# A change to a kernel

A Trainium2 kernel in raw Bass. Each change is traced through the code before it is run; then its result is given, and at the end why.

## The inputs

From the reference program:

~~~python
kernel_name = 'mk_flamingo_gated_d2_seqx_r8_d09d7f'
~~~

The reference program's inputs, by name, type and shape:

~~~text
x: float32 [8, 128, 256]
ctx_2048: float32 [8, 128, 256]
mask_Bx1x2048_fk1: float32 [8, 1, 256]
g_xattn: float32 [2]
g_ffn: float32 [2]
L0_xattn_Wq: float32 [128, 128]
L0_xattn_bq: float32 [128]
L0_xattn_Wk: float32 [128, 128]
L0_xattn_bk: float32 [128]
L0_xattn_Wv: float32 [128, 128]
L0_xattn_bv: float32 [128]
L0_ffn_sim_matrix: float32 [256, 16]
L0_ffn_gates: float32 [16]
L0_ffn_q_proj: float32 [16, 256, 128]
L0_ffn_k_proj: float32 [16, 256, 128]
L0_ffn_v_proj: float32 [16, 256, 128]
L0_ffn_o_proj: float32 [16, 128, 256]
L1_xattn_w: float32 [256]
L1_xattn_u: float32 [256]
L1_ffn_wg: float32 [256, 8]
L1_ffn_W: float32 [8, 256, 256]
L1_ffn_b: float32 [8, 256]
~~~

## The kernel

This version passes the check below. Parts that the changes do not touch are left out, as marked.

~~~python
from contextlib import ExitStack
import concourse.bass as bass
from concourse import mybir
ALU = mybir.AluOpType
ACT = mybir.ActivationFunctionType
AX = mybir.AxisListType
F32 = mybir.dt.float32
F32R = mybir.dt.float32r
U32 = mybir.dt.uint32
P = 128
NH = 16
HD = P // NH
QUADS = NH // 4
# ... lines 14 to 17 left out
def head_of(quad, j):
    return 8 * (quad // 2) + 2 * j + quad % 2
class Tally:
    def __init__(self, sem):
        self.sem, self.n = sem, 0
    def step(self, instruction):
        instruction.then_inc(self.sem, 1)
        self.n += 1
        return self.n
class Bank:
    def __init__(self, psum):
        self.psum, self.reader = psum, None
    def take(self, engine, sem, value):
        if self.reader is not None:
            engine.wait_ge(*self.reader)
        self.reader = (sem, value)
        return self.psum
def flamingo_two_layers(nc, x, ctx, ctxT, mask, maskT, g_xattn, g_ffn, wqT, wkT, wvT, bq, bk, bv, sim, gates,
                        wqkv, wo, wkv_w, wkv_u, wg, w1T, b1, out):
    NB, _, T = x.shape
    CC = T // P
    NE = wqkv.shape[0]
    QKV = wqkv.shape[2]
# ... lines 41 to 45 left out
    with es:
        def sb(name, shape, dt=F32):
            return es.enter_context(nc.sbuf_tensor(name, shape, dt))
        def sem(name):
            return es.enter_context(nc.semaphore(name))
# ... lines 51 to 53 left out
        ctx_b = [sb(f"ctx_b{i}", [P, T]) for i in range(2)]
# ... lines 55 to 66 left out
        ones = sb("ones", [P, P])
        zeros = sb("zeros", [P, P])
        minus_half = sb("minus_half", [P, NE])
# ... lines 70 to 73 left out
        sel_q_hi, sel_q_lo, sel_k_hi, sel_k_lo = (
            arena[:, n * QUADS * P:(n + 1) * QUADS * P].rearrange("p (q n) -> p q n", q=QUADS) for n in range(4))
        sel_aux_q, sel_aux_k = (
            arena[:, (2 + n) * NB * P:(3 + n) * NB * P].rearrange("p (b n) -> p b n", b=NB) for n in range(2))
        q_stack0, q_stack1, q_stack_max, k_stack = (
            arena[:, (4 + n) * QUADS * T:(5 + n) * QUADS * T].rearrange("p (q t) -> p q t", q=QUADS)
            for n in range(4))
        q_stack = [q_stack0, q_stack1]
        sel_max = sb("sel_max", [2 * NH, QUADS, P], F32R)
# ... lines 83 to 86 left out
        aux_q, aux_k = sb("aux_q", [P, T], F32R), sb("aux_k", [P, T], F32R)
        bn6 = sb("bn6", [P, NB, 6])
        mv = sb("mv", [P, NB, 2])
        var_eps, rstd = sb("var_eps", [P, NB]), sb("rstd", [P, NB])
# ... lines 91 to 97 stand in the diff
        max_rows = sb("max_rows", [2 * NH, T], F32R)
        probs = sb("probs", [P, 8, CC, T])
        o_raw = sb("o_raw", [P, 2, T])
        o_den = sb("o_den", [P, CC, 2 * NH // 2])
        o_tok = sb("o_tok", [P, CC, P])
        bn6f, mvf = sb("bn6f", [P, 6]), sb("mvf", [P, 2])
        vef, rstdf = sb("vef", [P, 1]), sb("rstdf", [P, 1])
        xn_f = sb("xn_f", [P, T])
        sq_junk = sb("sq_junk", [P, T])
        nsq, rnorm = sb("nsq", [P, NB]), sb("rnorm", [P, NB])
        xT_hi, xT_lo = (sb(n, [P, NB, CC, P], F32R) for n in ("xT_hi", "xT_lo"))
        simn = sb("simn", [P, CC, NE])
        sim_sq = sb("sim_sq", [P, CC, NE])
        sim_r = sb("sim_r", [P, NE])
        sim_hi, sim_lo = sb("sim_hi", [P, CC, NE], F32R), sb("sim_lo", [P, CC, NE], F32R)
        sgate = sb("sgate", [P, NE])
        lg, gated, pos, fb = (sb(n, [P, NB, NE]) for n in ("lg", "gated", "pos", "fb"))
        top8, topi_f = sb("top8", [P, NB, 8]), sb("topi_f", [P, NB, 8])
        topi = sb("topi", [P, NB, 8], U32)
        inact, gmax, esum, ersum = (sb(n, [P, NB]) for n in ("inact", "gmax", "esum", "ersum"))
        w_e, w_et = sb("w_e", [P, NB, NE]), sb("w_et", [P, NB, NE])
        w_raw, w_hi, w_lo = ([sb(f"{n}{i}", [P, CC, QKV], d) for i in range(2)]
# ... lines 120 to 127 stand in the diff
        scr, pat, patT = sb("scr", [P, P]), sb("pat", [P, P]), sb("patT", [P, P])
        row_m, row_nm, row_s, row_r = (sb(n, [P, 1]) for n in ("row_m", "row_nm", "row_s", "row_r"))
        ao_hi, ao_lo = sb("ao_hi", [P, P], F32R), sb("ao_lo", [P, P], F32R)
        acc_odd = q_f
        w_full, u_full = sb("w_full", [P, CC, P]), sb("u_full", [P, CC, P])
        kn = ctx_b[0]
# ... lines 134 to 146 left out
        nm1, s1, r1 = sb("nm1", [P, 1]), sb("s1", [P, 1]), sb("r1", [P, 1])
        combT = sb("combT", [NE1, P])
        acc1 = k_f
        bank = [es.enter_context(nc.psum_tensor(f"bank{i}", [P, 512], F32)) for i in range(8)]
# ... lines 151 to 157 stand in the diff
        vef_ready, rstd_ready, xn_ready, qk_mm, v_mm = (
            sem(n) for n in ("vef_ready", "rstd_ready", "xn_ready", "qk_mm", "v_mm"))
        kf_ready, qk_split, v_ready, q_mm, k_mm, q_stacked, k_stacked = (
            sem(n) for n in ("kf_ready", "qk_split", "v_ready", "q_mm", "k_mm", "q_stacked", "k_stacked"))
        p1_done, p1_read, negmax_ready, max_T, max_copied, max_mm, q_max_ready = (
            sem(n) for n in ("p1_done", "p1_read", "negmax_ready", "max_T", "max_copied", "max_mm", "q_max_ready"))
        p2_done, exp_done, av_done, o_read, o_T, otok_ready, o_back, x1_ready = (
            sem(n) for n in ("p2_done", "exp_done", "av_done", "o_read", "o_T", "otok_ready", "o_back", "x1_ready"))
        ve2_ready, rstd2_ready, xn2_ready, xn2_T, xT_ready, sq_done = (
            sem(n) for n in ("ve2_ready", "rstd2_ready", "xn2_ready", "xn2_T", "xT_ready", "sq_done"))
        simsq_ready, simsum_mm, simsum_ready, simr_ready, sg_exp = (
            sem(n) for n in ("simsq_ready", "simsum_mm", "simsum_ready", "simr_ready", "sg_exp"))
        routed, nsq_ready, rnorm_ready, gated_ready, exp_w, lg_read = (
            sem(n) for n in ("routed", "nsq_ready", "rnorm_ready", "gated_ready", "exp_w", "lg_read"))
        whi_ready, wlo_ready, shi_ready, slo_ready, moe_mm, moe_read = (
            sem(n) for n in ("whi_ready", "wlo_ready", "shi_ready", "slo_ready", "moe_mm", "moe_read"))
        qk_T, qkT_ready, scored, scr_ready, pat_exp, pat_ready, pat_T, patT_ready, ao_mm, ao_ready = (
            sem(n) for n in ("qk_T", "qkT_ready", "scored", "scr_ready", "pat_exp", "pat_ready", "pat_T",
                             "patT_ready", "ao_mm", "ao_ready"))
        oproj_mm, oproj_read, ve3_ready, rstd3_ready, kn_ready, kn_T, kT_ready = (
            sem(n) for n in ("oproj_mm", "oproj_read", "ve3_ready", "rstd3_ready", "kn_ready", "kn_T", "kT_ready"))
        arg1_ready, e1_ready, arg2_ready, e2_ready, ev_ready, e2v_ready, y_ready, y_T, x3_ready = (
            sem(n) for n in ("arg1_ready", "e1_ready", "arg2_ready", "e2_ready", "ev_ready", "e2v_ready", "y_ready",
                             "y_T", "x3_ready"))
        ve4_ready, rstd4_ready, xn4_ready, xn4_T, x4_split, lg4_mm, nm4_ready, ex4_ready, comb_ready = (
            sem(n) for n in ("ve4_ready", "rstd4_ready", "xn4_ready", "xn4_T", "x4_split", "lg4_mm", "nm4_ready",
                             "ex4_ready", "comb_ready"))
        comb_T, combT_ready, bias_mm, acc4_ready, l1_mm, l1_read, xout_ready, wkv_used = (
            sem(n) for n in ("comb_T", "combT_ready", "bias_mm", "acc4_ready", "l1_mm", "l1_read", "xout_ready",
                             "wkv_used"))
# ... lines 188 to 201 stand in the diff
            if n % 2 == 0:
                k = n // 2
                return (o_hi[:, 2 * k:2 * k + 2, :], o_lo[:, 2 * k:2 * k + 2, :],
                        wo[2 * k:2 * k + 2].rearrange("e h c -> h e c"))
            c, k = divmod(n // 2, NE1 // 2)
# ... lines 207 to 211 left out
        def _(sp):
            def load_side(n):
                sp.dma_start(pairs(s_raw[n % 2][:]), side_part(n)[2]).then_inc(s_in[n % 2], 16)
            def load_expert(e):
                sp.dma_start(w_raw[e % 2][:], wqkv[e].rearrange("(c p) n -> p c n", p=P)).then_inc(w_in[e % 2], 16)
            sp.dma_start(x_sb[:], x.rearrange("b p t -> p b t")).then_inc(ld_x, 16)
            sp.dma_start(ctx_b[0][:], ctx[0]).then_inc(ctx_in[0], 16)
            for dst, src in ((wqT_sb, wqT), (wkT_sb, wkT), (wvT_sb, wvT)):
                sp.dma_start(dst[:], src).then_inc(ld_wts, 16)
            for dst, src in ((bq_sb, bq), (bk_sb, bk), (bv_sb, bv)):
                sp.dma_start(dst[:], src).then_inc(ld_wts, 16)
            sp.wait_ge(consts, 1)
            for s in range(4):
                sp.dma_start(mask8[32 * s:32 * s + NB, :], mask).then_inc(ld_mask8, 16)
            sp.dma_start(mask_bc[:], mask.partition_broadcast(P)).then_inc(ld_mask, 16)
            sp.dma_start(mask_col[:], maskT.rearrange("(c p) b -> p c b", p=P)).then_inc(ld_mask, 16)
            for dst, src in ((gx_sb[:], g_xattn.partition_broadcast(P)), (gf_sb[:], g_ffn.partition_broadcast(P)),
                             (gates_sb[:], gates.partition_broadcast(P)),
                             (sim_sb[:], sim.rearrange("(c p) e -> p c e", p=P))):
                sp.dma_start(dst, src).then_inc(ld_small, 16)
            sp.dma_start(ctx_b[1][:], ctx[1]).then_inc(ctx_in[1], 16)
            for dst, src in ((wg_sb[:], wg.rearrange("(c p) e -> p c e", p=P)), (b1_sb[:], b1),
                             (w_sb[:], wkv_w),
                             (u_sb[:], wkv_u),
                             (ctxT_sb[:], ctxT.rearrange("(c p) b t -> p c b t", p=P))):
                sp.dma_start(dst, src).then_inc(ld_late, 16)
# ... lines 238 to 257 stand in the diff
                load_expert(e)
                sp.wait_ge(shi_ready, e - 1)
                sp.wait_ge(slo_ready, e - 1)
                load_side(e)
            for b in range(NB):
                sp.wait_ge(xout_ready, b + 1)
                sp.dma_start(out[b], x_sb[:, b, :]).then_inc(out_done, 16)
            sp.wait_ge(out_done, 16 * NB)
        @block.gpsimd
        def _(eng):
            g = nc.gpsimd
            made = Tally(consts)
# ... lines 270 to 273 left out
            eng.wait_ge(consts, made.n)
# ... lines 275 to 280 left out
            made.step(g.iota(iota_e[:], pattern=[[1, NE]], base=0, channel_multiplier=0,
                             allow_small_or_imprecise_dtypes=True))
            for i in range(2):
                made.step(g.memset(v_pad[i][:], 0.0))
            eng.wait_ge(consts, made.n)
            for i in range(2):
                by_pair = v_pad[i][:].rearrange("p c (g i) n -> p (c g) i n", i=2)
# ... lines 288 to 294 stand in the diff
            g.tensor_tensor(sim_r[:], sim_sq[:, 0, :], minus_half[:], ALU.pow).then_inc(simr_ready, 1)
            def expert_lo(e):
                eng.wait_ge(w_in[e % 2], 16 * (e // 2 + 1))
                eng.wait_ge(whi_ready, e + 1)
                if e >= 2:
                    eng.wait_ge(moe_mm, NB * (e - 1))
                g.tensor_tensor(w_lo[e % 2][:], w_raw[e % 2][:], w_hi[e % 2][:].bitcast(F32),
                                ALU.subtract).then_inc(wlo_ready, 1)
            def side_lo(n):
                eng.wait_ge(s_in[n % 2], 16 * (n // 2 + 1))
# ... lines 305 to 316 stand in the diff
                if e >= 2:
                    expert_lo(e)
                side_lo(e)
            for _, proj, wkv, last in TAIL:
# ... lines 321 to 329 left out
                if proj is not None:
                    eng.wait_ge(ve3_ready, proj + 1)
                    g.tensor_tensor(rstd[:, 0:1], var_eps[:, 0:1], minus_half[:, 0:1], ALU.pow).then_inc(rstd3_ready, 1)
                if wkv is not None:
                    eng.wait_ge(ve4_ready, wkv + 1)
                    g.tensor_tensor(rstd[:, 1:2], var_eps[:, 1:2], minus_half[:, 0:1], ALU.pow).then_inc(rstd4_ready, 1)
        @block.scalar
        def _(act):
# ... lines 338 to 341 left out
            a.activation(sgate[:], gates_sb[:], ACT.Exp, scale=-1.0).then_inc(sg_exp, 1)
            def expert_hi(e):
                act.wait_ge(w_in[e % 2], 16 * (e // 2 + 1))
                if e >= 2:
                    act.wait_ge(moe_mm, NB * (e - 1))
                a.activation(w_hi[e % 2][:], w_raw[e % 2][:], ACT.Copy).then_inc(whi_ready, 1)
# ... lines 348 to 394 stand in the diff
                if e >= 2:
                    expert_hi(e)
                side_hi(e)
            for att, proj, wkv, last in TAIL:
                if wkv is not None:
# ... lines 400 to 402 left out
                    a.activation(kT[:], bank[6][:, 0:T].rearrange("p (c t) -> p c t", c=CC), ACT.Copy).then_inc(kT_ready, 1)
                if att is not None:
# ... lines 405 to 407 left out
                    a.activation(qkT[:], bank[4][:, 0:2 * P].rearrange("p (c t) -> p c t", c=2),
                                 ACT.Copy).then_inc(qkT_ready, 1)
                if wkv is not None:
                    act.wait_ge(arg2_ready, wkv + 1)
                    a.activation(e2[:], arg2[:], ACT.Exp).then_inc(e2_ready, 1)
# ... lines 413 to 430 left out
        def _(eng):
# ... lines 432 to 449 left out
            for t, parts in ((sel_q_hi, (0, 1)), (sel_q_lo, (2,)), (sel_k_hi, (0, 2)), (sel_k_lo, (1,))):
                for quad in range(QUADS):
                    half, odd = divmod(quad, 2)
                    src = ident[:, 64 * half:64 * half + 64].rearrange("p (j n) -> p j n", n=16)[
                        :, :, HD * odd:HD * (odd + 1)]
                    dst = t[:, quad, :].rearrange("p (j n) -> p j n", j=4)
# ... lines 456 to 491 left out
            v.memset(pq[:, :, 0:1], 0.0).then_inc(setup_done, 1)
            def prepare(b):
                if b == 0:
                    eng.wait_ge(rstd_ready, 1)
                else:
                    eng.wait_ge(qk_mm, b)
                v.tensor_scalar(xn[:], x_sb[:, b, :], mv[:, b, 0:1], rstd[:, b:b + 1], ALU.subtract,
                                ALU.mult).then_inc(xn_ready, 1)
            def project(b):
                eng.wait_ge(ld_wts, 96)
                eng.wait_ge(qk_mm, b + 1)
                v.scalar_tensor_tensor(q_f[:], bank[5][:, 0:T], bq_sb[:], mask_bc[:, b, :], ALU.add,
                                       ALU.mult).then_inc(dve, 1)
                d.n += 1
                nq = d.n
                v.scalar_tensor_tensor(k_f[:], bank[5][:, T:2 * T], bk_sb[:], mask_bc[:, b, :], ALU.add,
                                       ALU.mult).then_inc(kf_ready, 1)
                if b >= 1:
                    eng.wait_ge(k_mm, 2 * b)
                eng.wait_ge(dve, nq)
                nq = d.step(v.tensor_copy(q_hi[:], q_f[:]))
                eng.wait_ge(kf_ready, b + 1)
                nk = d.step(v.tensor_copy(k_hi[:], k_f[:]))
                eng.wait_ge(dve, nq)
                d.step(v.tensor_tensor(q_lo[:], q_f[:], q_hi[:].bitcast(F32), ALU.subtract))
                eng.wait_ge(dve, nk)
                v.tensor_tensor(k_lo[:], k_f[:], k_hi[:].bitcast(F32), ALU.subtract).then_inc(qk_split, 1)
            def spread_values(b):
                eng.wait_ge(v_mm, b + 1)
# ... lines 521 to 538 stand in the diff
                    eng.wait_ge(max_T, b)
# ... lines 540 to 555 stand in the diff
                then(v.reciprocal(o_den[:].rearrange("p c (g i) -> p (c g) i", i=2), cols[:, :, 16:18]))
                then(v.tensor_tensor(o_den[:], o_den[:], mask_col[:, :, b:b + 1].to_broadcast([P, CC, NH]), ALU.mult))
                if b >= 1:
                    eng.wait_ge(o_back, b)
                v.tensor_tensor(o_tok[:].rearrange("p c (g i n) -> p (c g) i n", i=2, n=HD),
                                cols[:, :, 0:16].rearrange("p g (i n) -> p g i n", i=2),
                                o_den[:].rearrange("p c (g i) -> p (c g) i", i=2).unsqueeze(3).to_broadcast(
                                    [P, CC * NH // 2, 2, HD]), ALU.mult).then_inc(otok_ready, 1)
            def add_attention(b):
                eng.wait_ge(tanh_done, 2)
                eng.wait_ge(o_back, b + 1)
                v.scalar_tensor_tensor(x_sb[:, b, :], bank[5][:, 0:T], tgx[:, 0:1], x_sb[:, b, :], ALU.mult,
                                       ALU.add).then_inc(x1_ready, 1)
# ... lines 569 to 571 left out
                if b >= 1:
                    eng.wait_ge(rstd2_ready, b)
                v.tensor_scalar(vef[:], mvf[:, 1:2], EPS, None, ALU.add).then_inc(ve2_ready, 1)
            def normalise_second(b):
# ... lines 576 to 581 left out
            def split_second(b):
                eng.wait_ge(xn2_T, b + 1)
                src = bank[5][:, 0:T].rearrange("p (c n) -> p c n", c=CC)
                then(v.tensor_copy(xT_hi[:, b, :, :], src))
                v.tensor_tensor(xT_lo[:, b, :, :], src, xT_hi[:, b, :, :].bitcast(F32),
                                ALU.subtract).then_inc(xT_ready, 1)
            def other_constants():
                eng.wait_ge(ld_small, 64)
                v.tensor_tensor(sim_sq[:], sim_sb[:], sim_sb[:], ALU.mult).then_inc(simsq_ready, 1)
# ... lines 591 to 600 left out
            def router_sums():
                eng.wait_ge(simsum_mm, 1)
                v.tensor_scalar(sim_sq[:, 0, :], bank[5][:, 0:NE], 1e-24, None, ALU.max).then_inc(simsum_ready, 1)
            def router_columns():
                eng.wait_ge(simr_ready, 1)
# ... lines 606 to 634 stand in the diff
            eng.wait_ge(rnorm_ready, 1)
            eng.wait_ge(routed, 1)
            v.tensor_tensor(lg[:], bank[5][:, 0:NB * NE].rearrange("p (b e) -> p b e", b=NB),
                            rnorm[:].unsqueeze(2).to_broadcast([P, NB, NE]), ALU.mult).then_inc(lg_read, 1)
            eng.wait_ge(lg_read, 1)
            then(v.tensor_tensor(lg[:], lg[:], sgate[:].unsqueeze(1).to_broadcast([P, NB, NE]), ALU.subtract))
# ... lines 641 to 664 left out
            for e in range(NE):
                for b in range(NB):
                    n = NB * e + b
                    eng.wait_ge(moe_mm, n + 1)
                    src = bank[n % 8][:, 0:QKV]
# ... lines 670 to 677 left out
            def output_experts(b, ks):
                for k in ks:
                    n = NE // 2 * b + k
                    eng.wait_ge(oproj_mm, n + 1)
                    src = bank[n % 2]
# ... lines 683 to 756 left out
            def split_last(b):
                eng.wait_ge(xn4_T, b + 1)
                src = flat(bank[7][:, 0:T])
# ... lines 760 to 777 left out
            def last_experts(b):
# ... lines 779 to 782 left out
                for k in range(NE1 // 2):
                    n = NE1 // 2 * b + k
                    eng.wait_ge(l1_mm, n + 1)
                    src = bank[2 + n % 2]
# ... lines 787 to 847 left out
        def _(pe):
            banks = [Bank(b) for b in bank]
            stack_uses = [0]
            def stack_bank(b, use, reader, value):
                assert ST_PARITY[(b, use)] == stack_uses[0] % 2
                stack_uses[0] += 1
                return banks[6 + ST_PARITY[(b, use)]].take(pe, reader, value)
            def mm(out_, lhsT, rhs, start, stop):
                return nc.tensor.matmul(out_, lhsT, rhs, start=start, stop=stop)
            def split_product(out_, terms):
                steps = [s for lh, ll, rh, rl in terms for s in ((lh, rh), (lh, rl), (ll, rh))]
                for n, (l, r) in enumerate(steps):
                    last = mm(out_, l, r, n == 0, n == len(steps) - 1)
                return last
            def project(b):
                pe.wait_ge(setup_done, 1)
                pe.wait_ge(xn_ready, b + 1)
                pe.wait_ge(ctx_in[b % 2], 16 * (b // 2 + 1))
                ps = banks[5].take(pe, kf_ready, b + 1)
# ... lines 867 to 913 stand in the diff
                    pe.wait_ge(v_ready, 2 * CC * (b + 1))
                    banks[4].take(pe, o_read, b + 1)
                pe.wait_ge(exp_done, NH * b + 4 * quad + 4)
                for c in range(CC):
                    for j in range(4):
                        last = mm(bank[4][32 * j:32 * j + 32, half * T:(half + 1) * T],
                                  v_pad[b % 2][:, c, head_of(quad, j), :],
                                  probs[:, (4 * quad + j) % 8, c, :], first and c == 0, not first and c == CC - 1)
                last.then_inc(av_done, 1)
            def transpose_maxima(b):
                pe.wait_ge(negmax_ready, b + 1)
                ps = banks[5].take(pe, max_copied, b + 1)
                for c in range(CC):
                    last = nc.tensor.transpose(
# ... lines 928 to 940 stand in the diff
                for c in range(CC):
                    for f in range(2):
                        last = nc.tensor.transpose(ps[:, (2 * c + f) * P:(2 * c + f + 1) * P],
                                                   o_raw[:, f, c * P:(c + 1) * P], ident[:])
                last.then_inc(o_T, 1)
            def transpose_back(b):
                pe.wait_ge(otok_ready, b + 1)
                ps = banks[5].take(pe, x1_ready, b + 1)
                for c in range(CC):
                    last = nc.tensor.transpose(ps[:, c * P:(c + 1) * P], o_tok[:, c, :], ident[:])
                last.then_inc(o_back, 1)
            def transpose_second(b):
                pe.wait_ge(xn2_ready, b + 1)
                ps = banks[5].take(pe, xT_ready, b + 1)
# ... lines 955 to 994 stand in the diff
            for b in range(NB):
                last = split_product(ps[:, b * NE:(b + 1) * NE],
                                     [(xT_hi[:, b, c, :], xT_lo[:, b, c, :], sim_hi[:, c, :], sim_lo[:, c, :])
                                      for c in range(CC)])
            last.then_inc(routed, 1)
            for e in range(NE):
# ... lines 1001 to 1077 left out
_OUT = ((8, 128, 256), "float32")
def kernel(**inputs):
# ... lines 1080 to 1110 left out
    arrays, args = {}, []
    for name, value in laid.items():
        value = _np.ascontiguousarray(value)
        arrays[f"in_{name}_dram"] = value
        args.append(nc.dram_tensor(f"in_{name}_dram", value.shape, _mybir.dt.from_np(value.dtype),
                                   kind="ExternalInput").ap())
    args.append(nc.dram_tensor("out_dram", _OUT[0], _mybir.dt.from_np(_np.dtype(_OUT[1])),
# ... lines 1118 to 1121 left out
~~~

## The check

Each version is built for the chip and then run in the instruction-level simulator with its race detector on. The run must end, and the outputs must be finite and agree with the reference within bounds. A version can fail by a data race, a semaphore race, a deadlock, NaN or inf, wrong values, a read of memory that it has not written, or a refusal by the build. The simulator fills memory that was never written with NaN and refuses most reads of bytes that still belong to an earlier tile.

## Change 1, to the kernel above

~~~diff
--- before.py
+++ after.py
@@ -91,7 +91,7 @@
         xn = sb("xn", [P, T])
         q_f, k_f = sb("q_f", [P, T]), sb("k_f", [P, T])
         q_hi, q_lo, k_hi, k_lo = (sb(n, [P, T], F32R) for n in ("q_hi", "q_lo", "k_hi", "k_lo"))
-        k_pad = [sb(f"k_pad{i}", [P, 4, QUADS, T], F32R) for i in range(2)]
+        k_pad = sb("k_pad", [P, 2 * QUADS, 4, T], F32R)
         v_pad = [sb(f"v_pad{i}", [P, CC, NH, 32]) for i in range(2)]
         mx = sb("mx", [P, CC, NH])
         neg_max = sb("neg_max", [P, CC, 2, NH], F32R)
@@ -120,8 +120,8 @@
                              for n, d in (("w_raw", F32), ("w_hi", F32R), ("w_lo", F32R)))
         s_raw = [sb(f"s_raw{i}", [P, 2 * T]) for i in range(2)]
         qkv = probs[:].rearrange("p s c t -> p (s c t)")[:, 0:NB * QKV].rearrange("p (b n) -> p b n", b=NB)
-        o_hi = k_pad[0][:].rearrange("p j q t -> p (j q) t")
-        o_lo = k_pad[1][:].rearrange("p j q t -> p (j q) t")
+        o_hi, o_lo = (k_pad[:, n * QUADS:(n + 1) * QUADS].rearrange("p q j t -> p (q j) t")
+                      for n in range(2))
         w1_hi, w1_lo = (arena[:, n * CC * NE1 * T:(n + 1) * CC * NE1 * T].rearrange("p (c e t) -> p c e t", c=CC, e=NE1)
                         for n in range(2))
         qkT = sb("qkT", [P, 2, P])
@@ -151,7 +151,7 @@
         ld_x, ld_mask, ld_mask8, ld_wts, ld_small, ld_late = (
             sem(n) for n in ("ld_x", "ld_mask", "ld_mask8", "ld_wts", "ld_small", "ld_late"))
         ctx_in = [sem("ctx_in0"), sem("ctx_in1")]
-        kpad_in = sem("kpad_in")
+        kpad_in = [sem(f"kpad_in{i}") for i in range(2 * QUADS)]
         w_in, s_in = [sem("w_in0"), sem("w_in1")], [sem("s_in0"), sem("s_in1")]
         out_done = sem("out_done")
         consts, dve, setup_done, tanh_done = sem("consts"), sem("dve"), sem("setup_done"), sem("tanh_done")
@@ -188,14 +188,24 @@
         block = es.enter_context(nc.Block())
         def valid(*batches):
             return tuple(b if 0 <= b < NB else None for b in batches)
-        ATTENTION = [valid(i + 2, i + 1, i, i - 1) for i in range(-2, NB + 1)]
+        PEAK_LEAD = 21
+        NORMALISE, PROJECT, SPLIT = -39, -38, -37
+        STACK = (-34, -33, -32, -31)
+        NEGATE, MAX_T, MAX_ROWS = -5, -4, (-2, 0)
+        VALUES_MM, VALUES_SPREAD = -14, -13
+        VALUE_PRODUCTS = (5, 9, 13, 17)
+        HEADS_OUT, HEADS_T, HEADS_NORM, HEADS_BACK, ADD = 18, 19, 20, 22, 23
+        NORMALISE2, SECOND_T, SPLIT2 = 28, 30, 31
+        TICKS = range(NORMALISE, NH * (NB - 1) + SPLIT2 + 1)
+        def at(t, offset, work, *args):
+            b, rest = divmod(t - offset, NH)
+            if rest == 0 and 0 <= b < NB:
+                work(b, *args)
         TAIL = [valid(i, i - 1, i - 2, i - 3) for i in range(NB + 3)]
         ST_PARITY = {}
-        for prep, peak, _, _ in ATTENTION:
-            for use in ([(prep, u) for u in range(1, 5)] if prep is not None else []) + (
-                    [(peak + 1, u) for u in (5, 6)] if peak is not None else []) + (
-                    [(prep, 0)] if prep is not None else []):
-                ST_PARITY[use] = len(ST_PARITY) % 2
+        for t in TICKS:
+            for use, offset in [*enumerate(STACK + MAX_ROWS), (6, VALUES_MM)]:
+                at(t, offset, lambda b, u: ST_PARITY.setdefault((b, u), len(ST_PARITY) % 2), use)
         def st_bank(b, use):
             return bank[6 + ST_PARITY[(b, use)]][:]
         def side_part(n):
@@ -238,20 +248,20 @@
             for n in range(2):
                 load_expert(n)
                 load_side(n)
-            for prep, _, _, _ in ATTENTION:
-                if prep is None:
-                    continue
-                sp.wait_ge(k_stacked, 2 * (prep + 1))
-                if prep >= 2:
-                    sp.wait_ge(p2_done, NH * (prep - 1))
-                else:
-                    sp.wait_ge(setup_done, 1)
-                for j in range(4):
-                    sp.dma_start(k_pad[prep % 2][32 * j:32 * j + 32, j, :, :].bitcast(F32),
-                                 k_stack[32 * j:32 * j + 32, :, :].bitcast(F32)).then_inc(kpad_in, 16)
-                if prep + 2 < NB:
-                    sp.wait_ge(v_mm, prep + 1)
-                    sp.dma_start(ctx_b[prep % 2][:], ctx[prep + 2]).then_inc(ctx_in[prep % 2], 16)
+            for b in range(NB):
+                for quad in range(QUADS):
+                    n = QUADS * b + quad
+                    sp.wait_ge(k_stacked, 2 * b + quad // 2 + 1)
+                    if n >= 8:
+                        sp.wait_ge(p2_done, 4 * (n - 7))
+                    else:
+                        sp.wait_ge(setup_done, 1)
+                    for j in range(4):
+                        sp.dma_start(k_pad[32 * j:32 * j + 32, n % 8, j, :].bitcast(F32),
+                                     k_stack[32 * j:32 * j + 32, quad, :].bitcast(F32)).then_inc(kpad_in[n % 8], 16)
+                if b + 2 < NB:
+                    sp.wait_ge(v_mm, b + 1)
+                    sp.dma_start(ctx_b[b % 2][:], ctx[b + 2]).then_inc(ctx_in[b % 2], 16)
             for e in range(2, NE):
                 sp.wait_ge(whi_ready, e - 1)
                 sp.wait_ge(wlo_ready, e - 1)
@@ -288,7 +298,7 @@
                 for k in range(2):
                     made.step(g.memset(by_pair[:, :, k, 16 + k:17 + k], 1.0))
             for i in range(2):
-                made.step(g.memset(k_pad[i][:].bitcast(F32), 0.0))
+                made.step(g.memset(k_pad[:, QUADS * i:QUADS * (i + 1)].bitcast(F32), 0.0))
             eng.wait_ge(vef_ready, 1)
             g.tensor_tensor(rstd[:], var_eps[:], minus_half[:, 0:NB], ALU.pow).then_inc(rstd_ready, 1)
             eng.wait_ge(simsum_ready, 1)
@@ -305,12 +315,11 @@
                 eng.wait_ge(shi_ready, n + 1)
                 hi, lo, _ = side_part(n)
                 g.tensor_tensor(lo, pairs(s_raw[n % 2][:]), hi.bitcast(F32), ALU.subtract).then_inc(slo_ready, 1)
-            for prep, peak, main, fin in ATTENTION:
-                if fin is not None:
-                    eng.wait_ge(ve2_ready, fin + 1)
-                    g.tensor_tensor(rstdf[:], vef[:], minus_half[:, 0:1], ALU.pow).then_inc(rstd2_ready, 1)
-                if main in (1, 2):
-                    expert_lo(main - 1)
+            for e in range(2):
+                expert_lo(e)
+            for b in range(NB):
+                eng.wait_ge(ve2_ready, b + 1)
+                g.tensor_tensor(rstdf[:], vef[:], minus_half[:, 0:1], ALU.pow).then_inc(rstd2_ready, 1)
             eng.wait_ge(nsq_ready, 1)
             g.tensor_tensor(rnorm[:], nsq[:], minus_half[:, 0:NB], ALU.pow).then_inc(rnorm_ready, 1)
             for e in range(NE):
@@ -348,47 +357,46 @@
             def side_hi(n):
                 act.wait_ge(s_in[n % 2], 16 * (n // 2 + 1))
                 a.activation(side_part(n)[0], pairs(s_raw[n % 2][:]), ACT.Copy).then_inc(shi_ready, 1)
-            def exponentials(b, quad):
-                if 4 * b + quad >= 2:
-                    act.wait_ge(av_done, 4 * b + quad - 1)
-                for j in range(4):
-                    n = NH * b + 4 * quad + j
-                    act.wait_ge(p2_done, n + 1)
-                    a.activation(probs[:, n % 8, :, :], bank[2 + n % 2][:].rearrange("p (c t) -> p c t", c=CC),
-                                 ACT.Exp).then_inc(exp_done, 1)
-            def stack_copies(b, which):
-                done, stacked = (q_mm, q_stacked) if which == 0 else (k_mm, k_stacked)
-                dst = q_stack[b % 2] if which == 0 else k_stack
-                if which == 0 and b >= 2:
+            def exponential(n):
+                if n % 4 == 0 and n >= 8:
+                    act.wait_ge(av_done, n // 4 - 1)
+                act.wait_ge(p2_done, n + 1)
+                a.activation(probs[:, n % 8, :, :], bank[2 + n % 2][:].rearrange("p (c t) -> p c t", c=CC),
+                             ACT.Exp).then_inc(exp_done, 1)
+            def stack_copy(b, use):
+                half = use % 2
+                done, stacked, dst = ((q_mm, q_stacked, q_stack[b % 2]) if use < 2 else (k_mm, k_stacked, k_stack))
+                if use == 0 and b >= 2:
                     act.wait_ge(q_max_ready, 2 * (b - 1))
-                if which == 1 and b >= 1:
-                    act.wait_ge(kpad_in, 64 * b)
-                for half in range(2):
-                    act.wait_ge(done, 2 * b + half + 1)
-                    a.activation(dst[:, 2 * half:2 * half + 2, :],
-                                 st_bank(b, 1 + 2 * which + half).rearrange("p (q t) -> p q t", q=2),
-                                 ACT.Copy).then_inc(stacked, 1)
-            for prep, peak, main, fin in ATTENTION:
-                if fin is not None:
-                    act.wait_ge(av_done, 4 * (fin + 1))
-                    if fin >= 1:
-                        act.wait_ge(o_T, fin)
-                    a.activation(o_raw[:], bank[4][:].rearrange("p (f t) -> p f t", f=2), ACT.Copy).then_inc(o_read, 1)
-                for quad in range(QUADS):
-                    if main is not None:
-                        exponentials(main, quad)
-                    if prep is not None and quad in (1, 2):
-                        stack_copies(prep, quad - 1)
-                if fin is not None:
-                    act.wait_ge(xn2_ready, fin + 1)
-                    a.activation(sq_junk[:], xn_f[:], ACT.Square, accum_out=nsq[:, fin:fin + 1]).then_inc(sq_done, 1)
-                if peak is not None:
-                    act.wait_ge(max_T, peak + 1)
-                    if peak >= 1:
-                        act.wait_ge(max_mm, 2 * peak)
-                    a.activation(max_rows[:], bank[5][0:2 * NH, 0:T], ACT.Copy).then_inc(max_copied, 1)
-                if main in (0, 1):
-                    expert_hi(main)
+                if use >= 2 and b >= 1:
+                    for n in range(QUADS * (b - 1) + 2 * half, QUADS * (b - 1) + 2 * half + 2):
+                        act.wait_ge(kpad_in[n % 8], 64 * (n // 8 + 1))
+                act.wait_ge(done, 2 * b + half + 1)
+                a.activation(dst[:, 2 * half:2 * half + 2, :],
+                             st_bank(b, use).rearrange("p (q t) -> p q t", q=2), ACT.Copy).then_inc(stacked, 1)
+            def heads_out(b):
+                act.wait_ge(av_done, 4 * (b + 1))
+                if b >= 1:
+                    act.wait_ge(o_T, b)
+                a.activation(o_raw[:], bank[4][:].rearrange("p (f t) -> p f t", f=2), ACT.Copy).then_inc(o_read, 1)
+            def copy_maxima(b):
+                act.wait_ge(max_T, b + 1)
+                if b >= 1:
+                    act.wait_ge(max_mm, 2 * b)
+                a.activation(max_rows[:], bank[5][0:2 * NH, 0:T], ACT.Copy).then_inc(max_copied, 1)
+            def square_second(b):
+                act.wait_ge(xn2_ready, b + 1)
+                a.activation(sq_junk[:], xn_f[:], ACT.Square, accum_out=nsq[:, b:b + 1]).then_inc(sq_done, 1)
+            for t in TICKS:
+                if 0 <= t < NH * NB:
+                    exponential(t)
+                for use, offset in enumerate(STACK):
+                    at(t, offset, stack_copy, use)
+                at(t, MAX_T, copy_maxima)
+                at(t, HEADS_OUT, heads_out)
+                at(t, NORMALISE2 + 1, square_second)
+                if t in (6, 8):
+                    expert_hi(t // 2 - 3)
             act.wait_ge(gated_ready, 1)
             a.activation(w_e[:], gated[:], ACT.Exp).then_inc(exp_w, 1)
             for e in range(NE):
@@ -521,18 +529,18 @@
                 if b >= 2:
                     eng.wait_ge(av_done, 4 * (b - 1))
                 vp = v_pad[b % 2][:].rearrange("p c (g i) n -> p c g i n", i=2)
-                src = st_bank(b, 0)[:, 0:CC * P].rearrange("p (c g i n) -> p c g i n", c=CC, i=2, n=HD)
+                src = st_bank(b, 6)[:, 0:CC * P].rearrange("p (c g i n) -> p c g i n", c=CC, i=2, n=HD)
                 for c in range(CC):
                     for i in range(2):
                         v.tensor_scalar(vp[:, c, :, i, HD * i:HD * (i + 1)], src[:, c, :, i, :],
                                         mask_col[:, c, b:b + 1], None, ALU.mult).then_inc(v_ready, 1)
-            def maxima(b, quad):
-                for j in range(4):
-                    n = NH * b + 4 * quad + j
-                    h = head_of(quad, j)
-                    eng.wait_ge(p1_done, n + 1)
-                    v.tensor_reduce(mx[:, :, h], bank[n % 2][:].rearrange("p (c s) -> p c s", c=CC), axis=AX.X,
-                                    op=ALU.max).then_inc(p1_read, 1)
+            def maxima(n):
+                h = head_of(n % NH // 4, n % 4)
+                eng.wait_ge(p1_done, n + 1)
+                if n % NH == 0 and n:
+                    eng.wait_ge(negmax_ready, n // NH)
+                v.tensor_reduce(mx[:, :, h], bank[n % 2][:].rearrange("p (c s) -> p c s", c=CC), axis=AX.X,
+                                op=ALU.max).then_inc(p1_read, 1)
             def negate_maxima(b):
                 eng.wait_ge(p1_read, NH * (b + 1))
                 if b >= 1:
@@ -540,16 +548,14 @@
                 then(v.tensor_scalar(neg_max[:, :, 0, :], mx[:], -1.0, None, ALU.mult))
                 v.scalar_tensor_tensor(neg_max[:, :, 1, :], mx[:], -1.0, neg_max[:, :, 0, :].bitcast(F32), ALU.mult,
                                        ALU.subtract).then_inc(negmax_ready, 1)
-            def add_maxima(b):
-                if b >= 1:
-                    eng.wait_ge(p2_done, NH * b)
+            def add_maxima(b, half):
+                if b >= 1:
+                    eng.wait_ge(p2_done, NH * (b - 1) + 8 * (half + 1))
                 eng.wait_ge(q_stacked, 2 * (b + 1))
-                for half in range(2):
-                    eng.wait_ge(max_mm, 2 * b + half + 1)
-                    s = slice(2 * half, 2 * half + 2)
-                    v.tensor_tensor(q_stack_max[:, s, :],
-                                    st_bank(b + 1, 5 + half).rearrange("p (q t) -> p q t", q=2),
-                                    q_stack[b % 2][:, s, :].bitcast(F32), ALU.add).then_inc(q_max_ready, 1)
+                eng.wait_ge(max_mm, 2 * b + half + 1)
+                s = slice(2 * half, 2 * half + 2)
+                v.tensor_tensor(q_stack_max[:, s, :], st_bank(b, 4 + half).rearrange("p (q t) -> p q t", q=2),
+                                q_stack[b % 2][:, s, :].bitcast(F32), ALU.add).then_inc(q_max_ready, 1)
             def normalise_heads(b):
                 eng.wait_ge(o_T, b + 1)
                 cols = bank[5][:].rearrange("p (g n) -> p g n", n=32)
@@ -606,29 +612,24 @@
                 then(v.tensor_tensor(simn[:], sim_sb[:], sim_r[:].unsqueeze(1).to_broadcast([P, CC, NE]), ALU.mult))
                 then(v.tensor_copy(sim_hi[:], simn[:]))
                 v.tensor_tensor(sim_lo[:], simn[:], sim_hi[:].bitcast(F32), ALU.subtract).then_inc(simsum_ready, 1)
-            for prep, peak, main, fin in ATTENTION:
-                if prep is not None:
-                    prepare(prep)
-                for quad in range(QUADS):
-                    if peak is not None:
-                        maxima(peak, quad)
-                    if quad == 0 and prep is not None:
-                        project(prep)
-                    if fin is not None:
-                        if quad < 3:
-                            (normalise_heads, add_attention, normalise_second)[quad](fin)
-                if peak is not None:
-                    negate_maxima(peak)
-                if fin is not None:
-                    split_second(fin)
-                if peak is not None:
-                    add_maxima(peak)
-                if prep is not None:
-                    spread_values(prep)
-                if main == 0:
+            for t in TICKS:
+                at(t, NEGATE, negate_maxima)
+                if 0 <= t + PEAK_LEAD < NH * NB:
+                    maxima(t + PEAK_LEAD)
+                at(t, NORMALISE, prepare)
+                at(t, SPLIT, project)
+                for half, offset in enumerate(MAX_ROWS):
+                    at(t, offset + 1, add_maxima, half)
+                at(t, VALUES_SPREAD, spread_values)
+                at(t, HEADS_NORM, normalise_heads)
+                at(t, ADD, add_attention)
+                at(t, NORMALISE2, normalise_second)
+                at(t, SPLIT2, split_second)
+                if t == 2:
                     other_constants()
+                if t == 5:
                     router_sums()
-                if main == 1:
+                if t == 10:
                     router_columns()
             eng.wait_ge(sq_done, NB)
             v.tensor_scalar(nsq[:], nsq[:], 1e-24, None, ALU.max).then_inc(nsq_ready, 1)
@@ -867,47 +868,46 @@
                 mm(ps[:, 0:T], wqT_sb[:], xn[:], True, True)
                 mm(ps[:, T:2 * T], wkT_sb[:], ctx_b[b % 2][:], True, True).then_inc(qk_mm, 1)
             def project_values(b):
-                ps = stack_bank(b, 0, v_ready, 2 * CC * (b + 1))
+                ps = stack_bank(b, 6, v_ready, 2 * CC * (b + 1))
                 for c in range(CC):
                     mm(ps[:, c * P:(c + 1) * P], ctx_b[b % 2][:, c * P:(c + 1) * P], wvT_sb[:], True, False)
                     last = mm(ps[:, c * P:(c + 1) * P], ones[0:1, :], bv_sb[:], False, True)
                 last.then_inc(v_mm, 1)
-            def stack(b, which):
-                if b == 0:
-                    pe.wait_ge(setup_done, 1)
-                pe.wait_ge(qk_split, b + 1)
+            def stack(b, use):
+                if use == 0:
+                    pe.wait_ge(qk_split, b + 1)
                 hi, lo, s_hi, s_lo, aux, s_aux, done, stacked = (
-                    (q_hi, q_lo, sel_q_hi, sel_q_lo, aux_q, sel_aux_q, q_mm, q_stacked) if which == 0 else
+                    (q_hi, q_lo, sel_q_hi, sel_q_lo, aux_q, sel_aux_q, q_mm, q_stacked) if use < 2 else
                     (k_hi, k_lo, sel_k_hi, sel_k_lo, aux_k, sel_aux_k, k_mm, k_stacked))
-                for half in range(2):
-                    ps = stack_bank(b, 1 + 2 * which + half, stacked, 2 * b + half + 1)
-                    for n in range(2):
-                        quad, cols = 2 * half + n, slice(n * T, (n + 1) * T)
-                        mm(ps[:, cols], s_hi[:, quad, :], hi[:], True, False)
-                        mm(ps[:, cols], s_lo[:, quad, :], lo[:], False, False)
-                        last = mm(ps[:, cols], s_aux[:, b, :], aux[:], False, True)
-                    last.then_inc(done, 1)
-            def scores_for_maxima(b, quad):
-                if quad == 0:
+                half = use % 2
+                ps = stack_bank(b, use, stacked, 2 * b + half + 1)
+                for n in range(2):
+                    quad, cols = 2 * half + n, slice(n * T, (n + 1) * T)
+                    mm(ps[:, cols], s_hi[:, quad, :], hi[:], True, False)
+                    mm(ps[:, cols], s_lo[:, quad, :], lo[:], False, False)
+                    last = mm(ps[:, cols], s_aux[:, b, :], aux[:], False, True)
+                last.then_inc(done, 1)
+            def scores_for_maxima(n):
+                b, quad, j = n // NH, n % NH // 4, n % 4
+                if n % NH == 0:
                     pe.wait_ge(q_stacked, 2 * (b + 1))
-                    pe.wait_ge(kpad_in, 64 * (b + 1))
-                for j in range(4):
-                    n = NH * b + 4 * quad + j
-                    ps = banks[n % 2].take(pe, p1_read, n + 1)
-                    for c in range(CC):
-                        last = mm(ps[:, c * T:(c + 1) * T], q_stack[b % 2][:, quad, c * P:(c + 1) * P],
-                                  k_pad[b % 2][:, j, quad, :], True, True)
-                    last.then_inc(p1_done, 1)
-            def scores_transposed(b, quad):
-                if quad == 0:
-                    pe.wait_ge(q_max_ready, 2 * (b + 1))
-                for j in range(4):
-                    n = NH * b + 4 * quad + j
-                    ps = banks[2 + n % 2].take(pe, exp_done, n + 1)
-                    for c in range(CC):
-                        last = mm(ps[:, c * T:(c + 1) * T], k_pad[b % 2][:, j, quad, c * P:(c + 1) * P],
-                                  q_stack_max[:, quad, :], True, True)
-                    last.then_inc(p2_done, 1)
+                if j == 0:
+                    q = QUADS * b + quad
+                    pe.wait_ge(kpad_in[q % 8], 64 * (q // 8 + 1))
+                ps = banks[n % 2].take(pe, p1_read, n + 1)
+                for c in range(CC):
+                    last = mm(ps[:, c * T:(c + 1) * T], q_stack[b % 2][:, quad, c * P:(c + 1) * P],
+                              k_pad[:, n // 4 % 8, j, :], True, True)
+                last.then_inc(p1_done, 1)
+            def scores_transposed(n):
+                b, quad, j = n // NH, n % NH // 4, n % 4
+                if n % 8 == 0:
+                    pe.wait_ge(q_max_ready, n // 8 + 1)
+                ps = banks[2 + n % 2].take(pe, exp_done, n + 1)
+                for c in range(CC):
+                    last = mm(ps[:, c * T:(c + 1) * T], k_pad[:, n // 4 % 8, j, c * P:(c + 1) * P],
+                              q_stack_max[:, quad, :], True, True)
+                last.then_inc(p2_done, 1)
             def values(b, quad):
                 half, first = quad // 2, quad % 2 == 0
                 if quad == 0:
@@ -928,13 +928,12 @@
                         ps[0:2 * NH, c * P:(c + 1) * P],
                         neg_max[:, c, :, :].rearrange("p k h -> p (k h)").bitcast(F32), ident[:])
                 last.then_inc(max_T, 1)
-            def maxima_rows(b):
+            def maxima_rows(b, half):
                 pe.wait_ge(max_copied, b + 1)
-                for half in range(2):
-                    ps = stack_bank(b + 1, 5 + half, q_max_ready, 2 * b + half + 1)
-                    for n in range(2):
-                        last = mm(ps[:, n * T:(n + 1) * T], sel_max[:, 2 * half + n, :], max_rows[:], True, True)
-                    last.then_inc(max_mm, 1)
+                ps = stack_bank(b, 4 + half, q_max_ready, 2 * b + half + 1)
+                for n in range(2):
+                    last = mm(ps[:, n * T:(n + 1) * T], sel_max[:, 2 * half + n, :], max_rows[:], True, True)
+                last.then_inc(max_mm, 1)
             def transpose_heads(b):
                 pe.wait_ge(o_read, b + 1)
                 ps = banks[5].take(pe, otok_ready, b + 1)
@@ -955,40 +954,29 @@
                 for c in range(CC):
                     last = nc.tensor.transpose(ps[:, c * P:(c + 1) * P], xn_f[:, c * P:(c + 1) * P], ident[:])
                 last.then_inc(xn2_T, 1)
-            for prep, peak, main, fin in ATTENTION:
-                for quad in range(QUADS):
-                    if peak is not None:
-                        scores_for_maxima(peak, quad)
-                    if main is not None:
-                        scores_transposed(main, quad)
-                        if quad:
-                            values(main, quad - 1)
-                    if prep is not None:
-                        if quad == 0:
-                            project(prep)
-                        elif quad < 3:
-                            stack(prep, quad - 1)
-                    if fin is not None:
-                        if quad == 0:
-                            transpose_heads(fin)
-                        elif quad == 1:
-                            transpose_back(fin)
-                        elif quad == 3:
-                            transpose_second(fin)
-                if peak is not None:
-                    transpose_maxima(peak)
-                if main is not None:
-                    values(main, 3)
-                if peak is not None:
-                    maxima_rows(peak)
-                if prep is not None:
-                    project_values(prep)
-                if main == 0:
-                    pe.wait_ge(simsq_ready, 1)
-                    ps = banks[5].take(pe, simsum_ready, 1)
-                    for c in range(CC):
-                        last = mm(ps[:, 0:NE], ones[:], sim_sq[:, c, :], c == 0, c == CC - 1)
-                    last.then_inc(simsum_mm, 1)
+            def router_columns():
+                pe.wait_ge(simsq_ready, 1)
+                ps = banks[5].take(pe, simsum_ready, 1)
+                for c in range(CC):
+                    last = mm(ps[:, 0:NE], ones[:], sim_sq[:, c, :], c == 0, c == CC - 1)
+                last.then_inc(simsum_mm, 1)
+            for t in TICKS:
+                if 0 <= t + PEAK_LEAD < NH * NB:
+                    scores_for_maxima(t + PEAK_LEAD)
+                if 0 <= t < NH * NB:
+                    scores_transposed(t)
+                for quad, offset in enumerate(VALUE_PRODUCTS):
+                    at(t, offset, values, quad)
+                at(t, PROJECT, project)
+                at(t, MAX_T, transpose_maxima)
+                for use, offset in [*enumerate(STACK + MAX_ROWS), (6, VALUES_MM)]:
+                    at(t, offset, project_values if use == 6 else maxima_rows if use > 3 else stack,
+                       *(() if use == 6 else (use - 4,) if use > 3 else (use,)))
+                at(t, HEADS_T, transpose_heads)
+                at(t, HEADS_BACK, transpose_back)
+                at(t, SECOND_T, transpose_second)
+                if t == 4:
+                    router_columns()
             pe.wait_ge(xT_ready, NB)
             pe.wait_ge(simsum_ready, 2)
             ps = banks[5].take(pe, lg_read, 1)
~~~

### Trace

1. Hunks in order.
 - `k_pad`: two [P,4,4,256] tensors become one [P,8,4,256]; `o_hi`/`o_lo` become views of its halves.
 - `kpad_in` becomes eight semaphores.
 - The ATTENTION tuples are replaced by TICKS and offsets; `ST_PARITY` (banks 6/7) is recomputed from ticks, with max rows as uses 4, 5 and values as use 6.
 - SP: k_pad is loaded per quad, 8 slots.
 - GpSimd: memset halves; expert_lo(0), expert_lo(1), then the eight second rstd powers.
 - ACT: per-score exponentials, `stack_copy` per use, `heads_out`, `copy_maxima`, `square_second` by tick.
 - DVE: `maxima(n)`, `add_maxima(b, half)`, tick loop.
 - PE: `stack(b, use)`, scores per n, `maxima_rows(b, half)`, tick loop; bank 5 users by tick.

2. Space. Old k_pad is 2·4·4·256·4 = 32768 bytes per partition; new is 8·4·256·4 = 32768. There is no growth. `p q j t -> p (q j) t` merges adjacent dims, giving [P,16,256] as before. Seven more semaphores are added; the names printed stay well under the 256 that the Trainium skill gives per core.

3. k_pad slots. Quad n goes to slot n % 8, with four DMAs adding 64 to `kpad_in[n % 8]`. PE waits `64 * (q // 8 + 1)`, so quad 0 waits 64, quad 8 waits 128 on slot 0, and quad 31 waits 256 on slot 7. Is slot 0 overwritten while still read? Quad 8 waits `p2_done >= 4`, which are the four transposed scores of quad 0. The maxima scores of quad 0 come 21 ticks earlier on the same PE, where matmuls complete in program order. Closed by `sp.wait_ge(p2_done, 4 * (n - 7))`. The full-count waits also meet the skill's warning that partial DMA counts prove nothing.

4. k_stack reuse. `stack_copy(1, 2)` waits for slots 0 and 1 at 64; `stack_copy(1, 3)` for slots 2 and 3. These are the DMAs reading the half about to be written. Closed.

5. The removed `pe.wait_ge(setup_done, 1)` in `stack`: PE `project(0)` at tick -39+1 = -38 still has that wait, ahead of stack(0,0) at -34. Closed.

6. Probs. Exponential n=8 waits `av_done >= 1`; values(0,0) is at tick 5 on PE and needs exp_done 4, from ticks 0..3. No cycle, and slots 0..3 are free by then.

7. Bank 5. PE users mod 16: project 10, maxima transpose 12, heads 3, back 6, second 14. Readers: 11, 12 (ACT), 4, 7, 15. Router sums use tick 4, with the reader at 5. Each reader precedes the next taker in tick order. Closed.

8. q_stack_max halves. add_maxima(b, half) waits `p2_done >= 16(b-1) + 8(half+1)`; for b=1 half 0 that is 8, the readers of quads 0 and 1. scores_transposed(16) waits q_max_ready 3. The overwrite is protected.

9. Banks 6/7. The sequence of uses from TICKS, with index and parity:
 - S0..S3 of batch 0 at ticks -34..-31: 0,1,2,3.
 - S0..S3 of batch 1 at -18..-15: 4,5,6,7.
 - values(0) at -14: index 8, bank 6.
 - tick -2: STACK[0] gives t+34 = 32, so b=2: index 9, bank 7. Then MAX_ROWS[0], t+2 = 0, so b=0: index 10, bank 6.
 - tick -1: STACK[1], t+33 = 32, b=2: index 11, bank 7.
 - tick 0: STACK[2] b=2 index 12, bank 6; MAX_ROWS[1] b=0 index 13, bank 7.
 PE issues in this same order, so the parity assert holds.

10. What does stack(2,1) at tick -1 wait on? Bank 7 was last taken by stack(2,0), whose recorded reader is `stacked, 2 * b + half + 1` = (q_stacked, 5). `take` issues `engine.wait_ge(*self.reader)`, so PE waits q_stacked >= 5.

11. Who brings q_stacked to 5? Batches 0 and 1 give 4; the fifth is ACT's `stack_copy(2, 0)` at tick -2. Before it stands `if use == 0 and b >= 2: act.wait_ge(q_max_ready, 2 * (b - 1))`, hence q_max_ready >= 2. ACT is in order, so nothing later on ACT passes this wait.

12. Who brings q_max_ready to 2? Only `add_maxima` increments it. add_maxima(0,0) is at DVE tick -1 and waits max_mm 1, given by maxima_rows(0,0) at PE tick -2: this happens, giving 1. add_maxima(0,1) is at tick 1 and waits `max_mm, 2 * b + half + 1` = 2. The second max_mm comes from maxima_rows(0,1) on PE at tick 0, index 13.

13. Can PE reach index 13? It lies behind index 11 in the PE stream, and index 11 waits for q_stacked 5. The PE reorder window moves only weight loads, not matmuls past a semaphore wait. So the cycle is: PE stack(2,1) waits for ACT stack_copy(2,0), which waits for DVE add_maxima(0,1), which waits for PE maxima_rows(0,1), which is behind stack(2,1). DVE itself also stops at tick 0: maxima(21) waits p1_done 22, which PE issues only at tick 0.

14. Could the old order have avoided this? There add_maxima(0) ran in the iteration with peak=0, prep=1, and stack copies of batch 2 came in the next iteration, so q_max_ready was already 2. The new offset -34 for batch 2 is tick -2, before MAX_ROWS[1] at tick 0. The same WAR wait on the two-slot q_stack now points forward in PE order.

15. Does anything fail before tick -1? project(2) at -6 needs ctx_in[0] at 32; SP issues it after v_mm 1, from tick -14. project(1) on DVE at -21 needs k_mm 2, from ticks -32 and -31. negate_maxima(0) at -5 needs p1_read 16, from DVE ticks -21..-6. maxima(16) waits negmax_ready 1, set just before it in the same tick. maxima_rows(0,0) waits v_ready 4, from spread_values(0) at -13. All of these can be met, and no unordered access appears among them. GpSimd reaches expert_lo(0), which waits for ACT at tick 6, and simply waits.

16. Weighing. The k_pad ring, probs, bank 5 and q_stack_max accesses are ordered. The cycle of step 13 does not depend on timing: every schedule meets it at batch 2's second stack product, before any output is written. The forecast is a deadlock across PE, ACT and DVE.

Verdict before the run: it deadlocks (chance of passing: 3 in 100).

### Result

The version deadlocked.

~~~text
DeadlockException: Deadlock detected!
simulate(): machine quiescent with 40 timeline(s) still parked — deadlock:
  core 0 I-132: parked on SemWait { wait: SyncWait { sync_type: semaphore, id: 129, ant_name: Some("v_mm"), wait_mode: sem_ge_imm, wait_value: Some(2), wait_reg: None }, receive_overhead_ns: 0 }
  core 0 I-1489: parked on SemWait { wait: SyncWait { sync_type: semaphore, id: 137, ant_name: Some("p1_done"), wait_mode: sem_ge_imm, wait_value: Some(22), wait_reg: None }, receive_overhead_ns: 7 }
  core 0 I-3989: parked on SemWait { wait: SyncWait { sync_type: semaphore, id: 135, ant_name: Some("q_stacked"), wait_mode: sem_ge_imm, wait_value: Some(5), wait_reg: None }, receive_overhead_ns: 29 }
[cut]
~~~

## Trying a fix

Step 13 found it. I-3989, waiting for `q_stacked` 5, is PE's `stack(2, 1)`; I-1489, waiting for `p1_done` 22, is DVE's `maxima(21)`. The `STACK` offsets must put batch b+2's first product after `maxima_rows(b, 1)`; relaxing ACT's wait alone leaves bank 7 in a cycle.

~~~diff
--- before.py
+++ after.py
@@ -191,5 +191,5 @@
         PEAK_LEAD = 21
         NORMALISE, PROJECT, SPLIT = -39, -38, -37
-        STACK = (-34, -33, -32, -31)
+        STACK = (-31, -30, -29, -28)
         NEGATE, MAX_T, MAX_ROWS = -5, -4, (-2, 0)
         VALUES_MM, VALUES_SPREAD = -14, -13
~~~

`stack(2, 0)` moves to tick 1, after `maxima_rows(0, 1)` at 0, so `q_max_ready` 2 needs nothing behind it. Parities are recomputed; bank readers precede the next takers. K products end at -28, before DVE's split at -21 of batch 1, and copies precede the scores at -21. No memory or semaphore is added. The main risk is a later fault in ticks or left-out waits never reached before. Chance of passing: 87 in 100.

The patched version passed the check.

The run bears out the cause: with only the `STACK` offsets moved, the version passed; the patched version was not run on a chip. The patch cures the fault by taking PE's forward wait away, and keeps every wait. It gives up three ticks of lead: the last key product comes 7 ticks before batch b's first maxima scores instead of 10. By the printed order, a shift of two ticks would also break the cycle; that was not tried. So the "must" before the patch was too strict: `stack(2, 0)` may stand ahead of `maxima_rows(0, 1)`, and it is `stack(2, 1)`, the first taker that waits for `q_stacked` 5, that has to follow it. The remark on bank 7 holds if ACT's wait is split by halves, with `stack_copy(2, 1)` still waiting for `q_max_ready` 2: `maxima_rows(0, 1)` then waits for `q_stacked` 6. Dropping ACT's wait altogether would end the cycle, but would leave `q_stack[0]` to be overwritten before `add_maxima(0, 1)` has read it.

## Why change 1 failed

A wait for a buffer's release must not stand on PE ahead of the product that leads to that release. The rule comes from the code's semaphores, plus the Trainium skill's statement that matmuls keep program order. Before the change, both halves of `maxima_rows(0)` were issued an ATTENTION iteration ahead of batch 2's stack products, so the release never lay behind them. A chip would hang too (not run).

The trace in hindsight. The forecast was right. Steps 9 to 13 decided it, and they hold. One remark in step 15 is false, without effect on the forecast: GpSimd does not reach `expert_lo(0)`. It stops earlier, at `eng.wait_ge(simsum_ready, 1)`, which DVE's `router_sums` would supply only at tick 5. SP on `v_mm` 2 fits the cycle too: `project_values(1)` falls on tick 2. The failing run reached this point, so the prerequisites listed in step 15 for PE, ACT and DVE were met. The closures in steps 3, 6, 7 and 8 that concern work after tick -1 were not exercised by that run; the patched version ran through them and passed.

To carry over. When a kernel's iterations are re-timed into per-tick offsets, check each buffer-reuse wait with real ticks: the work that frees the two-slot buffer must be issued, on every engine in its chain, before the first instruction that waits for the refill.
